# A change to a kernel

A Trainium2 kernel in Tile. Each change is traced through the code before it is run; then its result is given, and at the end why.

## The inputs

The reference program's inputs, by name, type and shape:

~~~text
L0_attn_x: float32 [4, 512, 256]
L0_attn_W_K: float32 [16, 128, 256]
L0_attn_W_Q: float32 [16, 128, 256]
L0_attn_W_V: float32 [16, 128, 256]
L0_attn_W_O: float32 [256, 2048]
L0_ffn_weight: float32 [256, 256]
L0_ffn_bias: float32 [256]
L1_attn_in_proj_w: float32 [256, 8512]
L1_attn_conv_w: float32 [4352, 4]
L1_attn_conv_b: float32 [4352]
L1_attn_dt_bias: float32 [64]
L1_attn_A_log: float32 [64]
L1_attn_D_param: float32 [64]
L1_attn_norm_w: float32 [4096]
L1_attn_out_proj_w: float32 [4096, 256]
L1_ffn_gate_w: float32 [704, 256]
L1_ffn_up_w: float32 [704, 256]
L1_ffn_down_w: float32 [256, 704]
L1_ffn_gate_s: float32 [704]
L1_ffn_up_s: float32 [704]
L1_ffn_down_s: float32 [256]
~~~

## The kernel

This version passes the check below. Parts that the changes do not touch are left out, as marked.

~~~python
import math
from contextlib import ExitStack
import concourse.bass as bass
import concourse.tile as tile
from concourse import mybir
from concourse.masks import make_identity
from concourse._compat import with_exitstack
F32 = mybir.dt.float32
F16 = mybir.dt.float16
BF16 = mybir.dt.bfloat16
AF = mybir.ActivationFunctionType
ALU = mybir.AluOpType
AX = mybir.AxisListType
P = 128
B, S, D = 4, 512, 256
NB = S // P
NH, DH = 16, 128
HG = 4
NG = NH // HG
EPS = 1e-5
SW = 64.0
SX = 8.0
SQ = 8.0
SP = 16384.0
SZ = 8.0
NT = 32
GT = 4
# ... lines 28 to 36 stand in the diff
    tc: tile.TileContext,
    x: bass.AP,
    wqkv: bass.AP,
    wo: bass.AP,
    fw: bass.AP,
    fb: bass.AP,
    wtile: bass.AP,
# ... lines 44 to 55 left out
):
    nc = tc.nc
    PSUM = bass.MemoryType.PSUM
    const = ctx.enter_context(tc.tile_pool(name="const", bufs=1))
    ps = ctx.enter_context(tc.tile_pool(name="ps", bufs=1, space=PSUM))
    ident = const.tile([P, P], F32, name="ident")
    make_identity(nc, ident)
    identb = const.tile([P, P], BF16, name="identb")
    nc.vector.tensor_copy(identb, ident)
    maskneg = const.tile([P, P], BF16, name="maskneg")
    nc.gpsimd.memset(maskneg, 0.0)
    nc.gpsimd.affine_select(
# ... lines 68 to 70 left out
        compare_op=ALU.is_ge,
        fill=-1e10 * SQ * SQ,
        base=0,
        channel_multiplier=1,
    )
    acc = [const.tile([P, NB, D], F32, name=f"acc{b}") for b in range(B)]
# ... lines 77 to 83 stand in the diff
            nc.vector.bn_stats(out=st[:, i, :], in_=acc[b][:, i, :])
            nc.vector.bn_aggr(out=mv[:, i, :], in_=st[:, i, :])
        va = pool.tile([P, NB], F32, tag="ln_va", name=f"ln_va{b}", bufs=2)
        rs = pool.tile([P, NB], F32, tag="ln_rs", name=f"ln_rs{b}", bufs=2)
        t2 = pool.tile([P, NB], F32, tag="ln_t2", name=f"ln_t2{b}", bufs=2)
        nc.vector.tensor_scalar(va, mv[:, :, 1], EPS, None, ALU.add)
        nc.scalar.activation(t2, va, AF.Sqrt)
        nc.vector.reciprocal(rs, t2)
        nc.vector.tensor_tensor(t2, rs, rs, ALU.mult)
# ... lines 93 to 109 stand in the diff
                xnT[b][:, 1, c, :], pt, SX, xnT[b][:, 0, c, :], ALU.mult, ALU.subtract
            )
    def split_w(dst, src):
        nc.gpsimd.tensor_scalar(dst[:, 0], src, SW, 0.0, ALU.mult, ALU.add)
        nc.vector.scalar_tensor_tensor(
            dst[:, 1], src, SW, dst[:, 0], ALU.mult, ALU.subtract
        )
    HL = ((0, 0), (0, 1), (1, 0))
    dram = ctx.enter_context(tc.tile_pool(name="dram", bufs=1, space=bass.MemoryType.DRAM))
    lrs = [dram.tile([2 * NPC, 2, MH, S], BF16, name=f"lrs{b}") for b in range(B)]
    ecs = [dram.tile([MH, S], F32, name=f"ecs{b}") for b in range(B)]
    def tri(name, keep, base, cm, pat):
        t = const.tile([P, P], F32, name=name)
        nc.gpsimd.memset(t, 1.0)
        nc.gpsimd.affine_select(
            out=t, in_=t, pattern=[[pat, P]], compare_op=ALU.is_ge, fill=0.0,
# ... lines 126 to 128 left out
    upper = tri("upper", None, 0, -1, 1)
    slower = tri("slower", None, -1, 1, -1)
    upperb = const.tile([P, P], BF16, name="upperb")
    nc.vector.tensor_copy(upperb, upper)
    ones = const.tile([P, P], F32, name="ones")
    nc.vector.memset(ones, 1.0)
    CBd = [const.tile([P, NB, P], F32, name=f"CBd{b}") for b in range(B)]
# ... lines 136 to 143 stand in the diff
    nw_s = const.tile([P, NT], F32, name="nw_s")
    dp_s = const.tile([P, NT], F32, name="dp_s")
    dtb_s = const.tile([P, MH], F32, name="dtb_s")
    nA_s = const.tile([P, MH], F32, name="nA_s")
    wbd = const.tile([P, 2, 2, 320], F16, name="wbd")
    def l1_consts():
        nc.sync.dma_start(cw_s, cvw)
        nc.gpsimd.tensor_scalar(cws, cw_s, IPS, 0.0, ALU.mult, ALU.add)
# ... lines 152 to 158 stand in the diff
        nc.gpsimd.tensor_scalar(nA_s, nA_s, -1.0, 0.0, ALU.mult, ALU.add)
        raw = l0.tile([P, 2, 320], F32, tag="wraw", name="wbd_raw", bufs=2)
        nc.sync.dma_start(raw, wbcd)
        split_w(wbd, raw)
        on = pp_.tile([MH, S], BF16, name="onesb")
        nc.vector.memset(on, 1.0)
        for b in range(B):
            for m in range(NPC):
                nc.sync.dma_start(lrs[b][2 * m + 1, 0], on)
                nc.sync.dma_start(lrs[b][2 * m, 1], on)
# ... lines 169 to 191 stand in the diff
            for c in range(2):
                for hx, hw in HL:
                    nc.tensor.matmul(
                        pd[:, i * MH : (i + 1) * MH], xb[:, hx, c, i * P : (i + 1) * P],
                        wbd[:, hw, c, 256:320], start=(n == 0), stop=(n == 5),
                    )
                    n += 1
        dx, ab, u, ln, den = (t256(f"sp{q}") for q in range(5))
        pdv = pd.rearrange("p (a h) -> p a h", h=MH)[:, :NB]
        nc.vector.scalar_tensor_tensor(dx, pdv, IPS, bc3(dtb_s, NB, MH), ALU.mult, ALU.add)
        nc.vector.scalar_tensor_tensor(ab, dx, -1.0, dx, ALU.mult, ALU.max)
        nc.scalar.activation(ab, ab, AF.Exp, scale=-1.0)
        nc.vector.tensor_scalar(u, ab, 1.0, None, ALU.add)
        nc.scalar.activation(ln, u, AF.Ln)
        nc.vector.tensor_scalar(den, u, -1.0, 1e-30, ALU.add, ALU.add)
        nc.vector.reciprocal(u, den)
# ... lines 208 to 214 stand in the diff
        nc.vector.tensor_copy(d1, dA)
        d2 = t256("d2")
        nc.vector.tensor_tensor(d2, dA, d1, ALU.subtract)
        yield
        pw = psum("S", f"pw{b}", 3)
        mm = [
# ... lines 221 to 226 left out
        for q, (o, n, m, j) in enumerate(mm):
            nc.tensor.matmul(
                pw[:, o * MH : (o + n) * MH], m, dA[:, j : j + n, :].rearrange("p a h -> p (a h)"),
                start=(first[o] == q), stop=(last[o] == q),
            )
        nc.scalar.activation(
            wpr[b], pw.rearrange("p (a h) -> p a h", h=MH)[:, :6], AF.Exp
        )
        c1 = psum("S", f"c1{b}", 3)
        c2 = psum("S", f"c2{b}", 3)
        for i in range(NB):
            nc.tensor.matmul(
                c1[:MH, i * P : (i + 1) * P], d1[:, i, :], upperb, start=True, stop=True
            )
# ... lines 241 to 257 stand in the diff
                nc.vector.tensor_tensor(src, src, pc[:, 0], ALU.subtract)
            nc.sync.dma_start(lrs[b][2 * m + 1, 1], pc[:, 0])
            nc.sync.dma_start(lrs[b][2 * m, 0], pc[:, 1])
        yield
        bc = []
        for q in range(2):
            pu = psum("proj", f"pbc{b}_{q}", 2)
            n = 0
            for c in range(2):
                for hw, hx in HL:
                    nc.tensor.matmul(
                        pu, wbd[:, hw, c, q * P : (q + 1) * P], xb[:, hx, c, :],
# ... lines 270 to 279 stand in the diff
            pc = psum("S", f"pcb{b}_{J}", 3)
            nc.tensor.matmul(
                pc[:, : n * P], bc[0][:, J * P : (J + 1) * P], bc[1][:, J * P :],
# ... lines 283 to 302 stand in the diff
            for k in range(3):
                raw = l0.tile([P, 2, 512], F32, tag="wraw", name=f"wraw{g}_{k}", bufs=2)
                nc.scalar.dma_start(raw, wqkv[g, k])
                w = l0.tile([P, 2, 2, 512], F16, tag=f"w{k}", name=f"w{g}_{k}", bufs=2)
                split_w(w, raw)
                ws.append(w)
            raw = l0.tile([P, HG, D], F32, tag="wraw", name=f"wraw{g}_o", bufs=2)
            nc.scalar.dma_start(raw, wo[g])
            w = l0.tile([P, 2, HG, D], F16, tag="wo", name=f"wo{g}", bufs=2)
            split_w(w, raw)
            ws.append(w)
# ... lines 314 to 320 stand in the diff
                ALU.add,
            )
        fraw = l0.tile([P, 2, D], F32, tag="e", name="fraw", bufs=4)
        nc.sync.dma_start(fraw, fw.rearrange("(o p) i -> p o i", p=P))
        fal = l0.tile([P, 2], F32, name="fal", bufs=1)
        nc.vector.tensor_reduce(fal, fraw, AX.X, ALU.add, apply_absolute_value=True)
        nc.vector.tensor_scalar(fal, fal, 1.0 / D, None, ALU.mult)
        fbw = l0.tile([P, 2, D], F32, tag="e", name="fbw", bufs=4)
        for o in range(2):
            nc.vector.tensor_scalar(fbw[:, o], fraw[:, o], 0.0, 2.0, ALU.is_ge, ALU.mult)
            nc.vector.tensor_scalar(
                fbw[:, o], fbw[:, o], -1.0, fal[:, o : o + 1], ALU.add, ALU.mult
# ... lines 333 to 339 stand in the diff
                nc.tensor.transpose(
                    fpt[:, c * D + o * P : c * D + (o + 1) * P],
                    fbw[:, o, c * P : (c + 1) * P],
                    ident,
                )
        fpv = fpt.rearrange("p (c o) -> p c o", c=2)
        nc.scalar.activation(fwT[:, 0], fpv, AF.Copy, scale=SW)
        nc.vector.scalar_tensor_tensor(fwT[:, 1], fpv, SW, fwT[:, 0], ALU.mult, ALU.subtract)
        esc = 1.0 / (SQ * SQ * math.sqrt(DH))
        ksc = SQ / (SW * SX)
        def evac(hi, lo, src, sc):
            nc.scalar.activation(hi, src, AF.Copy, scale=sc)
            nc.vector.scalar_tensor_tensor(lo, src, sc, hi, ALU.mult, ALU.subtract)
        units = [(g, b, h) for g in range(NG) for b in range(B) for h in range(HG)]
        NU = len(units)
        W = {0: ws}
        V, QK, PT, Z = {}, {}, {}, {}
        E = {}
        def proj_v(g, b, i):
            wv, xb = W[g][2], xnT[b]
            if i == 0:
                V[g, b] = l0.tile([P, 2, NB, 512], F16, tag="v", name=f"v{g}_{b}", bufs=2)
            v = V[g, b]
            pv = psum("proj", f"pv{g}_{b}_{i}", 2)
            n = 0
            for c in range(2):
                for hx, hw in HL:
                    nc.tensor.matmul(
                        pv, xb[:, hx, c, i * P : (i + 1) * P], wv[:, hw, c, :],
# ... lines 369 to 371 left out
            evac(v[:, 0, i], v[:, 1, i], pv, ksc)
        def proj_qk(u, j):
            g, b, h = u
            nm = f"{g}_{b}_{h}"
            w, xb = W[g][j], xnT[b]
            if j == 0:
                QK[u] = l0.tile([P, 2, 2, S], F16, tag="qk", name=f"qk{nm}", bufs=3)
            qk = QK[u]
            pp = psum("proj", f"pp{nm}_{j}", 2)
            n = 0
            for c in range(2):
                for hw, hx in HL:
                    nc.tensor.matmul(
                        pp, w[:, hw, c, h * P : (h + 1) * P], xb[:, hx, c, :],
# ... lines 386 to 389 left out
        def scores(u, i):
# ... lines 391 to 393 left out
            sc = psum("S", f"s{nm}_{i}", 3)
            for m, (hq, hk) in enumerate(HL):
# ... lines 396 to 413 left out
        def transp(u, i):
# ... lines 415 to 417 left out
            if i == 0:
                PT[u] = l0.tile([P, 2, NB, S], F16, tag="pT", name=f"pT{nm}", bufs=2)
            pT = PT[u]
            pt = psum("pt", f"pt{nm}_{i}", 2)
            for j in range(i + 1):
                nc.tensor.transpose(
                    pt[:, j * P : (j + 1) * P], e[:, j * P : (j + 1) * P], ident
                )
            ptv = pt.rearrange("p (j q) -> p j q", q=P)[:, : i + 1]
            hi = pT[:, 0, : i + 1, i * P : n]
            nc.scalar.activation(hi, ptv, AF.Copy)
            nc.vector.tensor_tensor(pT[:, 1, : i + 1, i * P : n], ptv, hi, ALU.subtract)
        def attn_v(u):
            g, b, h = u
            nm = "%d_%d_%d" % u
            if h == 0:
                Z[g, b] = l0.tile([P, 2, HG, S], F16, tag="z", name=f"z{g}_{b}", bufs=2)
            z, v, pT = Z[g, b], V[g, b], PT.pop(u)
            zp = psum("z", f"zp{nm}", 1)
            for j in range(NB):
                for m, (hv, hp) in enumerate(HL):
# ... lines 439 to 444 left out
        def out_proj(g, b, i2):
            z, wog, xb = Z[g, b], W[g][3], xnT[b]
            po = psum("proj", f"po{g}_{b}_{i2}", 2)
            for k in range(2):
                i = 2 * i2 + k
                mm = [
                    (z[:, hz, h, i * P : (i + 1) * P], wog[:, hw, h, :])
                    for h in range(HG)
                    for hz, hw in HL
                ]
                if g == NG - 1:
                    mm += [
                        (xb[:, hx, c, i * P : (i + 1) * P], fwT[:, hw, c, :])
                        for c in range(2)
                        for hx, hw in HL
                    ]
                for n, (l, r) in enumerate(mm):
                    nc.tensor.matmul(
                        po[:, k * D : (k + 1) * D], l, r,
                        start=(n == 0), stop=(n == len(mm) - 1),
                    )
            dst = acc[b][:, 2 * i2 : 2 * i2 + 2, :]
            nc.vector.scalar_tensor_tensor(
                dst, po.rearrange("p (k d) -> p k d", k=2), 1.0 / (SW * SZ), dst,
                ALU.mult, ALU.add,
            )
        l1_consts()
        for i in range(NB):
# ... lines 473 to 478 stand in the diff
            pv = units[ui - 1] if 0 < ui <= NU else None
            nbatch = units[ui + HG] if ui + HG < NU else None
            wo_u = units[ui - 2] if ui >= 2 and units[ui - 2][2] == HG - 1 else None
            if nbatch and nbatch[1:] == (0, 0):
                W[nbatch[0]] = load_group(nbatch[0])
            for i in range(NB):
                if u:
                    scores(u, i)
                if i < 2 and nx:
                    proj_qk(nx, i)
                if i == 2 and nbatch:
                    proj_v(nbatch[0], nbatch[1], u[2])
                if i == 0 and pv:
                    transp(pv, NB - 1)
                if i > 0 and u:
                    transp(u, i - 1)
                if i == 1 and wo_u:
                    out_proj(wo_u[0], wo_u[1], 0)
                if i == 2 and wo_u:
# ... lines 498 to 514 stand in the diff
                    gw[:, 1, q], raw, SW, gw[:, 0, q], ALU.mult, ALU.subtract
                )
            dw = ff.tile([P, 2, NI, D], F16, name="dw")
            raw = ff.tile([P, NI, D], F32, name="draw")
            nc.sync.dma_start(raw[:, :5], dwn[: 5 * P].rearrange("(k p) d -> p k d", p=P))
            nc.sync.dma_start(raw[:64, 5], dwn[5 * P :])
            split_w(dw[:, :, :5], raw[:, :5])
            split_w(dw[:64, :, 5], raw[:64, 5])
# ... lines 523 to 538 stand in the diff
                    for q in range(2):
                        pt = psum("proj", f"ffp{b}_{m}_{q}", 2)
                        o = q * 704 + m * P
                        n = 0
                        for c in range(2):
                            for hw, hx in HL:
                                nc.tensor.matmul(
                                    pt[:r], gw[:, hw, c, o : o + r], xb[:, hx, c, :],
                                    start=(n == 0), stop=(n == 5),
                                )
# ... lines 549 to 558 stand in the diff
                    nc.scalar.activation(hd[:r, 0, m], th[:r], AF.Copy, scale=SHD)
                    nc.vector.scalar_tensor_tensor(
# ... lines 561 to 568 stand in the diff
                        for m in range(NI):
                            r = P if m < 5 else 64
                            for hh, hw in HL:
                                nc.tensor.matmul(
                                    po[:, k * D : (k + 1) * D],
                                    hd[:r, hh, m, i * P : (i + 1) * P], dw[:r, hw, m, :],
                                    start=(n == 0), stop=(n == 3 * NI - 1),
                                )
                                n += 1
                    t = ff.tile([P, 2, D], F32, tag="fot", name=f"fot{b}_{i2}", bufs=2)
                    nc.vector.tensor_tensor(
                        t, po.rearrange("p (k d) -> p k d", k=2), bc3(ds_s, 2, D), ALU.mult
                    )
# ... lines 582 to 606 stand in the diff
                    o = q * 256 + c * P
                    for hw, hx in HL:
                        nc.tensor.matmul(
                            pt, w[:, hw, o : o + P], xb[:, hx, c, :],
                            start=(n == 0), stop=(n == 5),
                        )
                        n += 1
                return pt
# ... lines 615 to 632 stand in the diff
                nm = f"{k}_{b}"
                xs = XS[u]
                px = psum("S", f"px{nm}", 3)
                for i in range(NB):
                    nc.tensor.transpose(
                        px[:, i * P : (i + 1) * P], xs[:, i * P : (i + 1) * P], ident
                    )
                xd = un.tile([P, NB, 2, 64], F32, tag="xd", name=f"xd{nm}", bufs=2)
                def bcw(ap, n):
                    return ap.rearrange("p a (h o) -> p a h o", o=1).to_broadcast([P, n, 2, 64])
                nc.vector.tensor_tensor(
                    xd, px.rearrange("p (a h c) -> p a h c", a=NB, h=2),
                    bcw(dtH[b][:, :, 2 * k : 2 * k + 2], NB), ALU.mult,
                )
                xt = un.tile([P, 6, 2, 64], F32, tag="xt", name=f"xt{nm}", bufs=2)
                for o, n in ((0, 3), (3, 2), (5, 1)):
                    nc.gpsimd.tensor_tensor(
                        xt[:, o : o + n], xd[:, :n],
                        bcw(wpr[b][:, o : o + n, 2 * k : 2 * k + 2], n), ALU.mult,
                    )
                XD[u], XT[u] = xd, xt
            LR, EB = {}, {}
            def st_load(u):
                k, b = u
                nm = f"{k}_{b}"
                lr = un.tile([2 * NPC, 2, 2, S], BF16, tag="lr", name=f"lr{nm}", bufs=2)
                nc.sync.dma_start(lr, lrs[b][:, :, 2 * k : 2 * k + 2, :])
                eb = un.tile([P, 384], F32, tag="eb", name=f"eb{nm}", bufs=2)
                for hh in range(2):
                    nc.sync.dma_start(
                        eb[hh * 64 : (hh + 1) * 64],
                        ecs[b][2 * k + hh : 2 * k + hh + 1, P:].to_broadcast([64, 384]),
                    )
                LR[u], EB[u] = lr, eb
            def st_e(u, hh):
                k, b = u
                nm = f"{k}_{b}_{hh}"
                lr = LR[u]
                pe = psum("S", f"pe{nm}", 3)
                for J in range(NB):
                    nc.tensor.matmul(
                        pe[:, J * P : (J + 1) * P], lr[:, 0, hh, J * P : (J + 1) * P],
                        lr[:, 1, hh, J * P : (J + 1) * P], start=True, stop=True,
                    )
                nc.scalar.activation(pe, pe, AF.Relu, scale=-1.0)
                nc.scalar.activation(pe, pe, AF.Exp, scale=-1.0)
                if hh == 0:
                    ST[u] = un.tile([P, 2, S], F32, tag="st", name=f"st{nm}", bufs=2)
                nc.vector.tensor_tensor(
                    ST[u][:, hh], pe, CBd[b].rearrange("p a q -> p (a q)"), ALU.mult
# ... lines 683 to 689 stand in the diff
                yd = psum("pt", f"yd{nm}", 2)
                for J in range(NB):
                    for hh in range(2):
                        nc.tensor.matmul(
                            yd[hh * 64 : (hh + 1) * 64, J * P : (J + 1) * P],
                            xd[:, J, hh, :], st[:, hh, J * P : (J + 1) * P],
                            start=True, stop=True,
                        )
                yo = psum("pt", f"yo{nm}", 2)
                for I in range(1, NB):
                    for J in range(I):
                        a, c = PAIR[J, I]
                        nc.tensor.matmul(
                            yo[:, I * P : (I + 1) * P],
# ... lines 704 to 729 stand in the diff
                if i % 2 == 0:
                    OP[0] = psum("z", f"op{g}_{b}_{i}", 1)
                po = OP[0]
# ... lines 733 to 743 stand in the diff
                    dst = oacc[b][:, i - 1 : i + 1, :]
                    pv = po.rearrange("p (k d) -> p k d", k=2)
                    if g == 0:
                        nc.scalar.copy(dst, pv)
                    else:
                        nc.vector.tensor_tensor(dst, dst, pv, ALU.add)
            def final(b):
                pv = psum("z", f"fv{b}", 1)
                for i in range(NB):
                    nc.tensor.matmul(
                        pv[:, i : i + 1], h2a[b][:, i * P : (i + 1) * P], ones[:, 0:1],
                        start=True, stop=True,
                    )
                va = un.tile([P, NB], F32, tag="fva", name=f"fva{b}", bufs=1)
# ... lines 758 to 771 stand in the diff
                        acc[b][:, i, :], oacc[b][:, i, :], rs[:, i : i + 1],
                        acc[b][:, i, :], ALU.mult, ALU.add,
                    )
                nc.sync.dma_start(out[b].rearrange("(i p) d -> p i d", p=P), acc[b])
            us = [
# ... lines 777 to 815 stand in the diff
        return w.reshape(NG, HG * DH, 2, P).transpose(0, 3, 2, 1)
    qkv = np.stack([wT(inp[f"L0_attn_W_{k}"]) for k in "QKV"], axis=1)
    ip = inp["L1_attn_in_proj_w"]
    DI = NT * P
    def tiles(w):
        return w.reshape(2, P, NT, P).transpose(2, 1, 0, 3)
    wtile = np.concatenate(
        [
            tiles(ip[:, DI : 2 * DI]).reshape(NT, P, 256),
            tiles(ip[:, :DI]).reshape(NT, P, 256),
            inp["L1_attn_out_proj_w"].reshape(NT, P, D),
# ... lines 827 to 829 left out
    def pad(v):
        t = np.zeros((NI * P,), v.dtype)
        t[:704] = v
        return t.reshape(NI, P).T
    wo = inp["L0_attn_W_O"].reshape(D, NG, HG, DH).transpose(1, 3, 2, 0)
    arrs = {
# ... lines 836 to 840 left out
        "wtile": wtile,
        "wbcd": ip[:, 2 * DI :].reshape(2, P, 320).transpose(1, 0, 2),
        "cvw": inp["L1_attn_conv_w"].reshape(NT + 2, P, 4).transpose(1, 0, 2),
        "cvb": inp["L1_attn_conv_b"].reshape(NT + 2, P).T,
        "nwt": inp["L1_attn_norm_w"].reshape(NT, P).T,
        "dpar": np.repeat(inp["L1_attn_D_param"], 64).reshape(NT, P).T,
# ... lines 847 to 857 left out
def kernel(**inputs):
# ... lines 859 to 866 left out
    for name, a in laid.items():
        arrays[f"in_{name}_dram"] = a
        args.append(
            nc.dram_tensor(
# ... lines 871 to 873 left out
    for i, (shape, dtype) in enumerate(_OUTS):
        dt = _mybir.dt.from_np(_np.dtype(dtype))
        args.append(nc.dram_tensor(f"out_{i}_dram", shape, dt, kind="ExternalOutput").ap())
# ... lines 877 to 881 left out
~~~

## The check

Each version is built for the chip and then run in the instruction-level simulator with its race detector on. The run must end, and the outputs must be finite and agree with the reference within bounds. A version can fail by a data race, a semaphore race, a deadlock, NaN or inf, wrong values, a read of memory that it has not written, or a refusal by the build. The simulator fills memory that was never written with NaN and refuses most reads of bytes that still belong to an earlier tile. Tile gives a tile its slot at its first write; tiles of one tag take their slots in the order in which the code first writes them, while other ready work may be reordered; a deadlock over slots is found when the kernel is built.

## Change 1, to the kernel above

~~~diff
--- before.py
+++ after.py
@@ -28,9 +28,10 @@
 NTG = NT // GT
 MH = 64
 NPC = 5
-SH = 2.0
+SH = 4.0
 SHD = 8.0
 NI = 6
+NF = 8
 @with_exitstack
 def kernel_body(
     ctx: ExitStack,
@@ -77,7 +78,8 @@
     xnT = [const.tile([P, 2, 2, S], F16, name=f"xnT{b}") for b in range(B)]
     def psum(tag, name, bufs, dt=F32):
         return ps.tile([P, 512], dt, tag=tag, name=name, bufs=bufs)
-    def layernorm_T(b, pool, ptag, pbufs):
+    def layernorm_T(b, ptag, pbufs):
+        pool = pp_
         st = pool.tile([P, NB, 6], F32, tag="ln_st", name=f"ln_st{b}", bufs=2)
         mv = pool.tile([P, NB, 2], F32, tag="ln_mv", name=f"ln_mv{b}", bufs=2)
         for i in range(NB):
@@ -93,17 +95,18 @@
         nc.vector.tensor_tensor(t2, t2, va, ALU.mult)
         nc.vector.tensor_scalar(t2, t2, -0.5, 1.5, ALU.mult, ALU.add)
         nc.vector.tensor_tensor(rs, rs, t2, ALU.mult)
-        xn = pool.tile([P, NB, D], F32, tag="ln_xn", name=f"ln_xn{b}", bufs=1)
+        xns = [ft(f"ln_xn{b}_{q}", (P, 2, D)) for q in range(2)]
         for i in range(NB):
             nc.vector.tensor_scalar(
-                xn[:, i, :], acc[b][:, i, :], mv[:, i, 0:1], rs[:, i : i + 1],
+                xns[i // 2][:, i % 2, :], acc[b][:, i, :], mv[:, i, 0:1], rs[:, i : i + 1],
                 ALU.subtract, ALU.mult,
             )
         for c in range(2):
             pt = psum(ptag, f"ln_pt{b}_{c}", pbufs)
             for i in range(NB):
                 nc.tensor.transpose(
-                    pt[:, i * P : (i + 1) * P], xn[:, i, c * P : (c + 1) * P], ident
+                    pt[:, i * P : (i + 1) * P],
+                    xns[i // 2][:, i % 2, c * P : (c + 1) * P], ident,
                 )
             nc.scalar.activation(xnT[b][:, 0, c, :], pt, AF.Copy, scale=SX)
             nc.vector.scalar_tensor_tensor(
@@ -136,8 +139,9 @@
     CBo = [const.tile([P, 6, P], F32, name=f"CBo{b}") for b in range(B)]
     dtH = [const.tile([P, NB, MH], F32, name=f"dtH{b}") for b in range(B)]
     wpr = [const.tile([P, 6, MH], F32, name=f"wpr{b}") for b in range(B)]
-    prep_ctx = ExitStack()
-    pp_ = prep_ctx.enter_context(tc.tile_pool(name="prep", bufs=1))
+    pp_ = ctx.enter_context(tc.tile_pool(name="prep", bufs=1))
+    def ft(name, shape=(P, S), dt=F32):
+        return pp_.tile(list(shape), dt, tag="f", name=name, bufs=NF)
     cw_s = const.tile([P, NT + 2, 4], F32, name="cw_s")
     cws = const.tile([P, NT + 2, 4], F32, name="cws")
     cb_s = const.tile([P, NT + 2], F32, name="cb_s")
@@ -152,7 +156,7 @@
         nc.sync.dma_start(cb_s, cvb)
         nc.sync.dma_start(nw_s, nwt)
         nc.sync.dma_start(dp_s, dpar)
-        nc.gpsimd.tensor_scalar(dp_s, dp_s, 0.5, 0.0, ALU.mult, ALU.add)
+        nc.gpsimd.tensor_scalar(dp_s, dp_s, SH, 0.0, ALU.mult, ALU.add)
         nc.sync.dma_start(dtb_s, dtb.rearrange("(o d) -> o d", o=1).to_broadcast([P, MH]))
         nc.sync.dma_start(nA_s, alog.rearrange("(o d) -> o d", o=1).to_broadcast([P, MH]))
         nc.scalar.activation(nA_s, nA_s, AF.Exp)
@@ -169,23 +173,21 @@
     def bc3(ap, n, w):
         return ap.rearrange("p (o d) -> p o d", o=1).to_broadcast([P, n, w])
     IPS = 1.0 / (SX * SW)
-    def conv_silu(u, k, pool, tagv, tagt, nm, xs, bv, bt):
-        v = pool.tile([P, S], F32, tag=tagv, name=f"cv{nm}", bufs=bv)
+    def conv(u, k, nm):
+        v = ft(f"cv{nm}")
         nc.scalar.activation(v, u, AF.Identity, bias=cb_s[:, k : k + 1], scale=cws[:, k, 3:4])
         for d in (1, 2, 3):
             nc.vector.scalar_tensor_tensor(
                 v[:, d:], u[:, : S - d], cws[:, k, 3 - d : 4 - d], v[:, d:],
                 ALU.mult, ALU.add,
             )
-        th = pool.tile([P, S], F32, tag=tagt, name=f"cth{nm}", bufs=bt)
-        nc.scalar.activation(th, v, AF.Tanh, scale=0.5)
-        nc.vector.scalar_tensor_tensor(xs, th, 1.0, v, ALU.add, ALU.mult)
+        return v
     def prep(b):
-        layernorm_T(b, pp_, "S", 3)
+        layernorm_T(b, "S", 3)
         yield
         xb = xnT[b]
         def t256(nm):
-            return pp_.tile([P, NB, MH], F32, tag="t256", name=f"{nm}{b}", bufs=6)
+            return ft(f"{nm}{b}", (P, NB, MH))
         pd = psum("proj", f"pd{b}", 2)
         for i in range(NB):
             n = 0
@@ -208,7 +210,7 @@
         nc.vector.scalar_tensor_tensor(ln, ln, 1e-30, u, ALU.add, ALU.mult)
         nc.vector.tensor_tensor(ln, ln, ab, ALU.mult)
         nc.vector.scalar_tensor_tensor(dx, dx, 0.0, ln, ALU.max, ALU.add)
-        nc.vector.tensor_scalar(dtH[b], dx, 0.5, None, ALU.mult)
+        nc.vector.tensor_scalar(dtH[b], dx, SH, None, ALU.mult)
         dA = t256("dA")
         nc.vector.tensor_tensor(dA, dx, bc3(nA_s, NB, MH), ALU.mult)
         d1 = pp_.tile([P, NB, MH], BF16, tag="d1", name=f"d1{b}", bufs=1)
@@ -241,17 +243,17 @@
             nc.tensor.matmul(
                 c2[:MH, i * P : (i + 1) * P], d2[:, i, :], upper, start=True, stop=True
             )
-        c2s = pp_.tile([MH, S], F32, tag="c2s", name=f"c2s{b}", bufs=1)
-        ec = pp_.tile([MH, S], F32, tag="ec", name=f"ec{b}", bufs=1)
+        c2s = ft(f"c2s{b}", (MH, S))
+        ec = ft(f"ec{b}", (MH, S))
         nc.scalar.copy(c2s, c2[:MH])
         nc.vector.tensor_tensor(ec, c1[:MH], c2s, ALU.add)
         nc.scalar.activation(ec, ec, AF.Exp)
         nc.sync.dma_start(ecs[b], ec)
-        r = pp_.tile([MH, S], F32, tag="cr", name=f"cr{b}", bufs=1)
+        r = ft(f"cr{b}", (MH, S))
         nc.scalar.copy(r, c1[:MH])
         for m in range(NPC):
             src = r if m < 3 else c2s
-            pc = pp_.tile([MH, 2, S], BF16, tag="pc", name=f"pc{b}_{m}", bufs=2)
+            pc = ft(f"pc{b}_{m}", (MH, 2, S), BF16)
             nc.vector.tensor_copy(pc[:, 0], src)
             nc.vector.tensor_scalar(pc[:, 1], pc[:, 0], -1.0, None, ALU.mult)
             if m not in (2, 4):
@@ -270,10 +272,10 @@
                         start=(n == 0), stop=(n == 5),
                     )
                     n += 1
-            xs = pp_.tile([P, S], F32, tag="bct", name=f"bct{b}_{q}", bufs=2)
-            conv_silu(pu, NT + q, pp_, "c2s", "cr", f"bc{b}_{q}", xs, 1, 1)
-            bc.append(xs)
+            bc.append(conv(pu, NT + q, f"bc{b}_{q}"))
             yield
+        for q in range(2):
+            nc.scalar.activation(bc[q], bc[q], AF.Silu)
         off = 0
         for J in range(NB):
             n = NB - J
@@ -283,20 +285,20 @@
                 start=True, stop=True,
             )
             nc.vector.scalar_tensor_tensor(
-                CBd[b][:, J, :], pc[:, :P], 0.25, upper, ALU.mult, ALU.mult
+                CBd[b][:, J, :], pc[:, :P], 1.0, upper, ALU.mult, ALU.mult
             )
             if n > 1:
                 nc.scalar.activation(
                     CBo[b][:, off : off + n - 1, :],
                     pc[:, P : n * P].rearrange("p (a q) -> p a q", q=P),
-                    AF.Copy, scale=0.25,
+                    AF.Copy,
                 )
             off += n - 1
             yield
     with tc.tile_pool(name="l0", bufs=2) as l0:
         for b in range(B):
             nc.sync.dma_start(acc[b], x[b].rearrange("(i p) d -> p i d", p=P))
-        fbias = const.tile([P, D], F32, name="fbias")
+        fbias = l0.tile([P, D], F32, name="fbias", bufs=1)
         nc.scalar.dma_start(fbias, fb.rearrange("(o d) -> o d", o=1).to_broadcast([P, D]))
         def load_group(g):
             ws = []
@@ -314,7 +316,7 @@
             return ws
         ws = load_group(0)
         for b in range(B):
-            layernorm_T(b, pp_, "S", 3)
+            layernorm_T(b, "S", 3)
             nc.gpsimd.tensor_tensor(
                 acc[b], acc[b],
                 fbias.rearrange("p (o d) -> p o d", o=1).to_broadcast([P, NB, D]),
@@ -333,7 +335,7 @@
             )
         nc.vector.tensor_tensor(fbw, fbw, fraw, ALU.subtract)
         nc.vector.tensor_tensor(fbw, fbw, fraw, ALU.add)
-        fwT = const.tile([P, 2, 2, D], F16, name="fwT")
+        fwT = l0.tile([P, 2, 2, D], F16, name="fwT", bufs=1)
         fpt = psum("S", "fpt", 3)
         for c in range(2):
             for o in range(2):
@@ -473,6 +475,14 @@
             proj_v(0, 0, i)
         proj_qk(units[0], 0)
         proj_qk(units[0], 1)
+        fill = []
+        def filler():
+            while fill:
+                try:
+                    next(fill[0])
+                    return
+                except StopIteration:
+                    fill.pop(0)
         for ui in range(NU + 2):
             u = units[ui] if ui < NU else None
             nx = units[ui + 1] if ui + 1 < NU else None
@@ -498,17 +508,28 @@
                     out_proj(wo_u[0], wo_u[1], 1)
                 if i == 3 and pv:
                     attn_v(pv)
-    for b in range(B):
-        for _ in prep(b):
-            pass
-    prep_ctx.close()
+                filler()
+            if wo_u and wo_u[0] == NG - 1:
+                fill.append(prep(wo_u[1]))
     with tc.tile_pool(name="l1", bufs=1) as l1:
         oacc = [l1.tile([P, NB, D], F32, name=f"oacc{b}") for b in range(B)]
         h2a = [l1.tile([P, S], F32, name=f"h2a{b}") for b in range(B)]
+        TW = {}
+        def load_tile(k):
+            raw = l1.tile([P, 768], F32, tag="traw", name=f"traw{k}", bufs=2)
+            nc.sync.dma_start(raw, wtile[k])
+            w = l1.tile([P, 2, 512], F16, tag="tw", name=f"tw{k}", bufs=6)
+            wo_ = l1.tile([P, 2, D], F16, tag="two", name=f"two{k}", bufs=8)
+            nc.gpsimd.tensor_scalar(
+                raw[:, 512:], raw[:, 512:], nw_s[:, k : k + 1], 1.0, ALU.mult, ALU.mult
+            )
+            split_w(w, raw[:, :512])
+            split_w(wo_, raw[:, 512:])
+            TW[k] = w, wo_
         with tc.tile_pool(name="ff", bufs=1) as ff:
             gw = ff.tile([P, 2, 2, 1408], F16, name="gw")
             for q in range(2):
-                raw = ff.tile([P, 1408], F32, tag="graw", name=f"graw{q}", bufs=2)
+                raw = ff.tile([P, 1408], F32, tag="graw", name=f"graw{q}", bufs=1)
                 nc.sync.dma_start(raw, gup[:, q])
                 nc.gpsimd.tensor_scalar(gw[:, 0, q], raw, SW, 0.0, ALU.mult, ALU.add)
                 nc.vector.scalar_tensor_tensor(
@@ -523,16 +544,17 @@
             gs_s = ff.tile([P, 2, NI], F32, name="gs_s")
             nc.sync.dma_start(gs_s, gus)
             gu2 = ff.tile([P, NI], F32, name="gu2")
-            nc.vector.tensor_tensor(gu2, gs_s[:, 0], gs_s[:, 1], ALU.mult)
-            nc.vector.tensor_scalar(gu2, gu2, 0.5 * IPS * IPS, None, ALU.mult)
+            nc.vector.tensor_scalar(gu2, gs_s[:, 1], IPS, None, ALU.mult)
             gsh = ff.tile([P, NI], F32, name="gsh")
-            nc.vector.tensor_scalar(gsh, gs_s[:, 0], 0.5 * IPS, None, ALU.mult)
+            nc.vector.tensor_scalar(gsh, gs_s[:, 0], IPS, None, ALU.mult)
             ds_s = ff.tile([P, D], F32, name="ds_s")
             nc.sync.dma_start(ds_s, dws.rearrange("(o d) -> o d", o=1).to_broadcast([P, D]))
             nc.vector.tensor_scalar(ds_s, ds_s, 1.0 / (SW * SHD), None, ALU.mult)
-            def ffn(b):
+            HD = {}
+            def ffn_up(b):
                 xb = xnT[b]
-                hd = ff.tile([P, 2, NI, S], F16, tag="hd", name=f"hd{b}", bufs=1)
+                hd = ff.tile([P, 2, NI, S], F16, tag="hd", name=f"hd{b}", bufs=2)
+                HD[b] = hd
                 for m in range(NI):
                     r = P if m < 5 else 64
                     pg = []
@@ -549,10 +571,7 @@
                                 n += 1
                         pg.append(pt)
                     th = ff.tile([P, S], F32, tag="fth", name=f"fth{b}_{m}", bufs=2)
-                    nc.scalar.activation(th[:r], pg[0][:r], AF.Tanh, scale=gsh[:r, m : m + 1])
-                    nc.vector.scalar_tensor_tensor(
-                        th[:r], th[:r], 1.0, pg[0][:r], ALU.add, ALU.mult
-                    )
+                    nc.scalar.activation(th[:r], pg[0][:r], AF.Silu, scale=gsh[:r, m : m + 1])
                     nc.vector.scalar_tensor_tensor(
                         th[:r], pg[1][:r], gu2[:r, m : m + 1], th[:r], ALU.mult, ALU.mult
                     )
@@ -561,8 +580,10 @@
                         hd[:r, 1, m], th[:r], SHD, hd[:r, 0, m], ALU.mult, ALU.subtract
                     )
                     yield
+            def ffn_down(b):
+                hd = HD[b]
                 for i2 in range(2):
-                    po = psum("proj", f"ffo{b}_{i2}", 2)
+                    po = psum("z", f"ffo{b}_{i2}", 1)
                     for k in range(2):
                         i = 2 * i2 + k
                         n = 0
@@ -582,25 +603,30 @@
                     dst = acc[b][:, 2 * i2 : 2 * i2 + 2, :]
                     nc.gpsimd.tensor_tensor(dst, dst, t, ALU.add)
                     yield
-            for b in range(B):
-                for _ in ffn(b):
+            for k in range(GT):
+                load_tile(k)
+            for b in range(B + 1):
+                down = ffn_down(b - 1) if b > 0 else iter(())
+                if b < B - 1:
+                    for n, _ in enumerate(ffn_up(b)):
+                        filler()
+                        if n in (1, 3):
+                            next(down, None)
+                elif b == B - 1:
+                    while fill:
+                        filler()
+                    for n, _ in enumerate(ffn_up(b)):
+                        if n in (1, 3):
+                            next(down, None)
+                for _ in down:
                     pass
         with tc.tile_pool(name="un", bufs=2) as un:
-            TW, HT = {}, {}
-            XS, XD, XT, ST, SG = {}, {}, {}, {}, {}
+            HT = {}
+            XV, XS, XD, XT, ST, SG, HH = {}, {}, {}, {}, {}, {}, {}
             def f2k(tag, nm, bufs):
                 return un.tile([P, S], F32, tag=tag, name=f"{tag}{nm}", bufs=bufs)
-            def load_tile(k):
-                raw = un.tile([P, 768], F32, tag="traw", name=f"traw{k}", bufs=2)
-                nc.sync.dma_start(raw, wtile[k])
-                w = un.tile([P, 2, 768], F16, tag="tw", name=f"tw{k}", bufs=6)
-                nc.gpsimd.tensor_scalar(
-                    raw[:, 512:], raw[:, 512:], nw_s[:, k : k + 1], 1.0, ALU.mult, ALU.mult
-                )
-                split_w(w, raw)
-                TW[k] = w
             def in_proj(k, b, q, nm):
-                xb, w = xnT[b], TW[k]
+                xb, w = xnT[b], TW[k][0]
                 pt = psum("proj", f"ip{nm}_{q}", 2)
                 n = 0
                 for c in range(2):
@@ -615,18 +641,16 @@
             def st_a(u):
                 k, b = u
                 nm = f"{k}_{b}"
-                pu = in_proj(k, b, 0, nm)
-                xs = f2k("xs", nm, 3)
-                conv_silu(pu, k, un, "cv", "th", nm, xs, 2, 2)
-                XS[u] = xs
+                XV[u] = conv(in_proj(k, b, 0, nm), k, nm)
             def st_g(u):
                 k, b = u
                 nm = f"{k}_{b}"
+                xs = f2k("xs", nm, 6)
+                nc.scalar.activation(xs, XV.pop(u), AF.Silu)
+                XS[u] = xs
                 pg = in_proj(k, b, 1, nm)
-                th = f2k("th", "g" + nm, 2)
-                nc.scalar.activation(th, pg, AF.Tanh, scale=0.5 * IPS)
-                sg = f2k("sg", nm, 2)
-                nc.vector.scalar_tensor_tensor(sg, th, 1.0, pg, ALU.add, ALU.mult)
+                sg = f2k("sg", nm, 6)
+                nc.scalar.activation(sg, pg, AF.Silu, scale=IPS)
                 SG[u] = sg
             def st_t(u):
                 k, b = u
@@ -683,7 +707,7 @@
                 )
             PAIR = {(0, 1): (0, 0), (0, 2): (3, 1), (0, 3): (5, 2),
                     (1, 2): (1, 3), (1, 3): (4, 4), (2, 3): (2, 5)}
-            def st_y(u, kk):
+            def st_y(u):
                 k, b = u
                 nm = f"{k}_{b}"
                 st, xd, xt = ST.pop(u), XD.pop(u), XT.pop(u)
@@ -704,26 +728,29 @@
                             xt[:, a].rearrange("p h c -> p (h c)"), CBo[b][:, c, :],
                             start=(J == 0), stop=(J == I - 1),
                         )
-                y = f2k("y", nm, 2)
+                y = ft("y" + nm)
                 nc.vector.scalar_tensor_tensor(
                     y, XS.pop(u), dp_s[:, k : k + 1], yd, ALU.mult, ALU.add
                 )
-                t = f2k("t", nm, 1)
+                t = ft("t" + nm)
                 nc.vector.tensor_tensor(t[:, P:], yo[:, P:], EB.pop(u), ALU.mult)
                 nc.gpsimd.tensor_tensor(y[:, P:], y[:, P:], t[:, P:], ALU.add)
-                h = f2k("h", nm, 2)
-                nc.vector.tensor_tensor(h, y, SG.pop(u), ALU.mult)
-                ht = HT[u[0] // GT, b]
-                nc.scalar.activation(ht[:, 0, kk], h, AF.Copy, scale=SH * IPS)
-                nc.vector.scalar_tensor_tensor(
-                    ht[:, 1, kk], h, SH * IPS, ht[:, 0, kk], ALU.mult, ALU.subtract
-                )
+                nc.gpsimd.tensor_tensor(y, y, SG.pop(u), ALU.mult)
+                HH[u] = y
+            def st_h(u, kk):
+                k, b = u
+                nm = f"{k}_{b}"
+                if kk == 0:
+                    HT[k // GT, b] = un.tile([P, 2, GT, S], F16, tag="ht", name=f"ht{nm}", bufs=2)
+                h = HH.pop(u)
+                ht = HT[k // GT, b]
+                nc.scalar.copy(ht[:, 0, kk], h)
+                nc.vector.tensor_tensor(ht[:, 1, kk], h, ht[:, 0, kk], ALU.subtract)
                 if k == 0:
-                    nc.scalar.activation(h2a[b], h, AF.Square, scale=IPS)
+                    nc.scalar.activation(h2a[b], h, AF.Square)
                 else:
-                    sq = f2k("t", "q" + nm, 1)
-                    nc.scalar.activation(sq, h, AF.Square, scale=IPS)
-                    nc.gpsimd.tensor_tensor(h2a[b], h2a[b], sq, ALU.add)
+                    nc.scalar.activation(h, h, AF.Square)
+                    nc.gpsimd.tensor_tensor(h2a[b], h2a[b], h, ALU.add)
             OP = {}
             def st_o(g, b, i):
                 ht = HT[g, b]
@@ -733,11 +760,11 @@
                 o = (i % 2) * D
                 n = 0
                 for kk in range(GT):
-                    w = TW[g * GT + kk]
+                    w = TW[g * GT + kk][1]
                     for hh, hw in HL:
                         nc.tensor.matmul(
                             po[:, o : o + D], ht[:, hh, kk, i * P : (i + 1) * P],
-                            w[:, hw, 512:768], start=(n == 0), stop=(n == 3 * GT - 1),
+                            w[:, hw, :], start=(n == 0), stop=(n == 3 * GT - 1),
                         )
                         n += 1
                 if i % 2 == 1:
@@ -758,14 +785,14 @@
                 rs = un.tile([P, NB], F32, tag="frs", name=f"frs{b}", bufs=1)
                 t2 = un.tile([P, NB], F32, tag="ft2", name=f"ft2{b}", bufs=1)
                 nc.vector.tensor_scalar(
-                    va, pv[:, :NB], 1.0 / (4.0 * NT * P), EPS, ALU.mult, ALU.add
+                    va, pv[:, :NB], 1.0 / (SH * SH * NT * P), EPS, ALU.mult, ALU.add
                 )
                 nc.scalar.activation(t2, va, AF.Sqrt)
                 nc.vector.reciprocal(rs, t2)
                 nc.vector.tensor_tensor(t2, rs, rs, ALU.mult)
                 nc.vector.tensor_tensor(t2, t2, va, ALU.mult)
                 nc.vector.tensor_scalar(t2, t2, -0.5, 1.5, ALU.mult, ALU.add)
-                nc.vector.tensor_scalar(t2, t2, 1.0 / (2.0 * SH * SW), None, ALU.mult)
+                nc.vector.tensor_scalar(t2, t2, 1.0 / (SH * SW), None, ALU.mult)
                 nc.vector.tensor_tensor(rs, rs, t2, ALU.mult)
                 for i in range(NB):
                     nc.vector.scalar_tensor_tensor(
@@ -777,39 +804,42 @@
                 (g * GT + kk, b) for g in range(NTG) for b in range(B) for kk in range(GT)
             ]
             NUN = len(us)
-            for k in range(GT):
-                load_tile(k)
+            NSS = NUN // GT
             st_load(us[0])
             st_load(us[1])
-            for s in range(-2, NUN + 2 * GT):
-                ua = us[s + 2] if s + 2 < NUN else None
-                ut = us[s + 1] if 0 <= s + 1 < NUN else None
-                uy = us[s] if 0 <= s < NUN else None
-                if ua:
-                    st_a(ua)
-                    q = s + 2
-                    if q // 16 < NTG - 1 and q % 16 >= 12:
-                        load_tile((q // 16 + 1) * GT + q % 4)
-                if ut:
-                    st_e(ut, 0)
-                    st_e(ut, 1)
-                    st_t(ut)
-                    st_g(ut)
-                if uy:
-                    g, kk = uy[0] // GT, uy[0] % GT
-                    if kk == 0:
-                        HT[g, uy[1]] = un.tile(
-                            [P, 2, GT, S], F16, tag="ht", name=f"ht{g}_{uy[1]}", bufs=2
-                        )
-                    st_y(uy, kk)
-                    if s + 2 < NUN:
-                        st_load(us[s + 2])
-                so = s - GT
-                if 0 <= so < NUN:
+            for kk in range(GT):
+                st_a(us[kk])
+            for kk in range(GT):
+                st_g(us[kk])
+            for s in range(NUN + GT + 1):
+                kk = s % GT
+                u = us[s] if s < NUN else None
+                nx = us[s + GT] if s + GT < NUN else None
+                pv = us[s - 1] if 0 < s <= NUN else None
+                if u:
+                    st_e(u, 0)
+                    st_e(u, 1)
+                if pv:
+                    st_y(pv)
+                    if s + 1 < NUN:
+                        st_load(us[s + 1])
+                if u:
+                    st_t(u)
+                if nx:
+                    st_a(nx)
+                    if nx[1] == B - 1 and nx[0] + GT < NT:
+                        load_tile(nx[0] + GT)
+                so = s - GT - 1
+                if so >= 0:
                     k, b = us[so]
                     st_o(k // GT, b, k % GT)
                     if k == NT - 1:
                         final(b)
+                if pv:
+                    st_h(pv, (s - 1) % GT)
+                if kk == GT - 1 and nx:
+                    for q in range(GT):
+                        st_g(us[s + 1 + q])
 def host_layout(inp):
     import numpy as np
     def wT(w):
~~~

### Trace

1. The hunks, in order.
- `SH` 2→4; `NF = 8` is new.
- `layernorm_T` drops its pool argument; `ln_xn` becomes two tiles of tag `f`.
- `pp_` stays open to the end; `ft` makes tag `f` tiles, 8 slots of 2048 bytes.
- `dp_s` is scaled by SH. `conv_silu` becomes `conv`, which returns the value before silu.
- In `prep`, t256, c2s, ec, cr, pc and bct all move to tag `f`; dtH takes SH; CB scales become 1.
- `fbias` and `fwT` move to `l0`. `filler` runs `prep` between attention units.
- `load_tile` moves to `l1`: `tw` [P,2,512] ×6, `two` [P,2,D] ×8.
- `graw` has 1 buffer, `hd` 2. `ffn` splits into up and down; down uses PSUM tag `z`.
- Silu replaces Tanh. The main loop is reordered, and `st_h` is split out.

2. Scaling of the mixer. Before, xs was 2·silu and dtH 0.5·dt, so xd was true; now xs is silu and dtH 4·dt, so xd is 4×true. `dp_s` holds 4·D, so yd, yo and the skip all carry 4. B and C were doubled and corrected by 0.25; both are now plain with 1.0. sg was 2·512·silu and is now silu. Thus h is 4×true and ht is its direct copy; the old ht was 1024·true·2/512 = 4×true, the same.

3. Normalisation. h2a is now 16·true², divided by SH·SH·NT·P. The output factor was 1/(2·2·64) and is now 1/(4·64). The values agree.

4. FFN scaling. `gsh` = gs0·IPS feeds Silu, and `gu2` = gs1·IPS multiplies pg[1]. The product is silu(g)·up, as the tanh form gave. The `scalar_tensor_tensor` has one PSUM input (pg[1]) and `th` in SBUF, which the PSUM page's one-PSUM-input limit for VectorE allows.

5. Can `prep(b)` overwrite xnT[b] or read acc[b] too early? It is appended after `out_proj(3,b,0)` at i=1 and `out_proj(3,b,1)` at i=2 of that ui. Units (3,b,3) have indices 51, 55, 59, 63, so the appends come at the ends of ui 53, 57, 61 and 65. All projections of xnT[b] are traced before that, so Tile sees plain WAR and RAW in code order.

6. Is each prep traced before its consumer? The visible yields are 1 + 1 + 1 + 2 + 4 = 9, so ten calls. prep0 starts at ui 54 and has 16 calls before ui 58; prep1 likewise from 58; prep2 has 16 in ui 62 to 65. prep3 gets up to 18 calls in `ffn_up(0..2)`, and `while fill: filler()` drains the rest before `ffn_up(3)`. `ffn_down(3)`, which changes acc[3], comes after its layernorm. No consumer precedes its producer.

7. Does any PSUM tile stay open across a yield? pd is read by dx, pu by `conv`, c1/c2 by ec/c2s/r, and each pcb by CBd/CBo, all before their yields. `ffn_up` uses both pg before its yield; `ffn_down` reads po before its own. None holds a bank while other work asks for the tag.

8. Tag `f` slots in prep. The softplus block holds dx, ab, u, ln, den (5); dA then d2 follow; later c2s, ec, r and a few pc. bc holds two. The live count in code order stays at or below 8, and preps run one after another. None of these waits on a later tile of the tag.

9. Tag `f` in the main loop. At step s: y(pv), t, then cv(nx). At s=3, cv4..cv6 are live, plus y2, t2 and cv7, six in all; `st_h` frees y and `st_g` frees the four cv. There is room.

10. Loop by hand. Prologue: st_a and st_g for units 0..3; loads for 0 and 1.
- s=0: st_e(0), st_t(0), st_a(4).
- s=1: st_e(1), st_y(0), st_load(2), st_t(1), st_a(5), st_h(0, kk 0) creates ht.
- s=3: st_a(7), then st_g(4..7). xs live: 3 and 4..7, five of 6; sg the same.
- s=5: st_o(0) reads ht of units 0..3, finished by st_h(3) at s=4.
- s=128: st_y(127), st_h(127). s=132: so=127, st_o, final(3). The range ends at 132.
xd, xt, lr, eb and st each need at most two. ht j+2 starts at s=4j+9, after the last read of ht j at 4j+8.

11. Slots of `tw`. load_tile(4) is at s=8, 5 at s=9, 6 at s=10. tw0..3 are still wanted: unit 12's gate projection, `in_proj(k, b, 1)`, is traced at the end of s=11. So tw6 has no slot at its place in the code. Is that a cycle? tw0's last reader is st_g(12); it needs cv12, a proj bank, and xs/sg slots from units up to 10. None of those reads tw6, whose first reader is st_a(18) at s=14. The proj tiles before st_g(12) use only tw0..3. The blocked GpSimd write can be passed by other ready work, so there is no cycle. traw7 waits only for traw5. tw7 follows tw6 in the same way.

12. Slots of `two`: 0..7 fill eight. two8 comes at s=24, and two0 was last read at so=15, s=20.

13. `hd`: up(b) writes one slot while down(b-1) reads the other; `for _ in down` finishes before up(b+1). At m=5 only 64 rows are read of hd and dw. At b=B only down(3) runs.

14. Space in the `un` phase, bytes per partition.
- const: 1024 + acc 16384 + xnT 16384 + 1792 + CBd 8192 + CBo 12288 + dtH 4096 + wpr 6144 + 1088 + 160 + 256 + 512 + wbd 2560 = 70880.
- prep: 16384 + 192 + 64 + 192 + 512 + 1024 = 18368.
- l1: 16384 + 8192 + 6144 + 12288 + 8192 = 51200.
- un: xs 12288 + sg 12288 + xd/xt 10240 + lr 8192 + eb 3072 + st 8192 + ht 16384 + 96 = 70752.
The total is 211200 against about 208 KiB. It fits with about 1,600 to spare.

15. Other phases. ff: gw 11264, graw 5632, dw and draw 12288, ds 1024, hd 24576, fth and fot 8192, about 63100; with 140448 this is near 203500. l0 is near 203000 if tag `e` is 2048 bytes each; its size is in left-out lines. Both are below the limit.

16. New operands. The GpSimd ops on y, SG and h2a are all in SBUF. `t[:, P:]` is the only part written and the only part read. `ht` at fp16 is read and written by ScalarE and VectorE in SBUF. The Trainium skill's ScalarE page ("ScalarE: Activation LUTs") lists Silu; in-place use on bc[q] is elementwise.

17. Weighing. No fault was found. The riskiest access is tw6's first write ahead of tw0's release, closed by `st_g(us[s + 1 + q])` depending on nothing of tw6. The thin space margin and Silu's accuracy are the remaining doubts. The forecast is that the version passes.

Verdict before the run: it passes the check (chance of passing: 80 in 100).

### Result

The version passed the check.

## Why change 1 passed

A near version deadlocked:

~~~text
DeadlockException: Deadlock detected!
Tile traw8_13437 (needed by I-13438, InstDMACopy from kernel.py::520) is waiting for a slot of tag 'traw' of pool 'l1' (bufs=2); all of that tag's slots are held by traw6_12071, traw7_12161.
Tile tw6_12073 (needed by I-12075, InstTensorScalarPtr from kernel.py::116) is waiting for a slot of tag 'tw' of pool 'l1' (bufs=6); all of that tag's slots are held by tw0_10070, tw1_10076, tw2_10082, tw3_10088, tw4_11893, tw5_11983.
Tile eb4_0_12521 (needed by I-12522, InstDMACopy from kernel.py::684) is waiting for a slot of tag 'eb' of pool 'un' (bufs=2); all of that tag's slots are held by eb2_3_12353, eb3_3_12437.
[cut]
~~~

From that version to this one (the hunks that bear on the fault; 2 others are left out):

~~~diff
--- before.py
+++ after.py
@@ -519,10 +519,12 @@
             raw = l1.tile([P, 768], F32, tag="traw", name=f"traw{k}", bufs=2)
             nc.sync.dma_start(raw, wtile[k])
-            w = l1.tile([P, 2, 768], F16, tag="tw", name=f"tw{k}", bufs=6)
+            w = l1.tile([P, 2, 512], F16, tag="tw", name=f"tw{k}", bufs=6)
+            wo_ = l1.tile([P, 2, D], F16, tag="two", name=f"two{k}", bufs=8)
             nc.gpsimd.tensor_scalar(
                 raw[:, 512:], raw[:, 512:], nw_s[:, k : k + 1], 1.0, ALU.mult, ALU.mult
             )
-            split_w(w, raw)
-            TW[k] = w
+            split_w(w, raw[:, :512])
+            split_w(wo_, raw[:, 512:])
+            TW[k] = w, wo_
         with tc.tile_pool(name="ff", bufs=1) as ff:
             gw = ff.tile([P, 2, 2, 1408], F16, name="gw")
@@ -625,5 +627,5 @@
                 return un.tile([P, S], F32, tag=tag, name=f"{tag}{nm}", bufs=bufs)
             def in_proj(k, b, q, nm):
-                xb, w = xnT[b], TW[k]
+                xb, w = xnT[b], TW[k][0]
                 pt = psum("proj", f"ip{nm}_{q}", 2)
                 n = 0
@@ -759,9 +761,9 @@
                 n = 0
                 for kk in range(GT):
-                    w = TW[g * GT + kk]
+                    w = TW[g * GT + kk][1]
                     for hh, hw in HL:
                         nc.tensor.matmul(
                             po[:, o : o + D], ht[:, hh, kk, i * P : (i + 1) * P],
-                            w[:, hw, 512:768], start=(n == 0), stop=(n == 3 * GT - 1),
+                            w[:, hw, :], start=(n == 0), stop=(n == 3 * GT - 1),
                         )
                         n += 1
~~~

The place most easily broken is the six-slot tag `tw`. `load_tile(6)` is traced at s=10 with tw0 to tw5 filling the slots, so tw6 waits for tw0.

In this version tw0's last reader is the gate projection of unit 12, `st_g(us[s + 1 + q])` at s=11. That comes before tw6's first reader, `st_a` of unit 18 at s=14. The output weights sit apart in `two`, eight slots, through `TW[k] = w, wo_`.

In the near version one tile held all 768 columns, so `st_o` of unit 15 at s=20 still read tw0. It needs y15 (s=16), which in tag `f` is first written after cv18 (s=14), and cv18 needs tw6. That closes the cycle.

The message shows tw6 waiting on tw0 to tw5. eb4_0 waits on eb2_3 and eb3_3, the operands of `st_y` for units 14 and 15, which fits y14 and y15 standing behind cv18. traw8 waits on traw6 and traw7, held because tw6 and tw7 are unwritten. The link through tag `f` is likely; the message does not name it.

The deciding rule, slot at first write and first writes in code order within a tag, comes from the stated check. The near version never became a program.

On a chip. No chip run of this version is shown, and a pass in the simulator leaves that open.

The trace in hindsight. The forecast was right. Step 11 decided it: it found the tw6 wait and the reader that ends it. It did not consider how merging the output columns would lengthen tw0's life, though step 12 placed that last read at s=20.

One phrase is false. Step 11, "xs/sg slots from units up to 10": with six slots, `st_g` of unit 12 needs only units up to 6 released.

Step 14 recounts to 211200, leaving about 1,600. Keeping `fbias` and `fwT` in `const` would add 3072 and give 214272, over about 212,800 (not run). Steps 14 and 15 left out whatever the unprinted lines allocate; the pass settles that the space fits, and that Silu meets the check's bounds in the simulator.

To carry over. When weights in a rotating tag serve both an early and a late stage, find the last reader of the oldest tile. Check that it does not wait, through another tag's first-write order, on a reader of the tile that wants its slot.
